# A change to a kernel

A Trainium2 kernel in raw Bass. Each change is traced through the code before it is run; then its result is given, and at the end why.

## The inputs

The reference program's inputs, by name, type and shape:

~~~text
x: float32 [64, 64, 128]
ctx_1024: float32 [64, 64, 128]
L0_attn_Wq: float32 [128, 64]
L0_attn_Wk: float32 [128, 16]
L0_attn_Wv: float32 [128, 32]
L0_attn_Wp: float32 [128, 128]
L0_attn_bp: float32 [128]
L0_xattn_igate_kernel: float32 [384, 8]
L0_xattn_igate_bias: float32 [8]
L0_xattn_fgate_kernel: float32 [384, 8]
L0_xattn_fgate_bias: float32 [8]
L0_xattn_outnorm_weight: float32 [8, 16]
L0_ffn_ternary_weight: int32 [128, 128]
L0_ffn_bias: float32 [128]
L0_ffn_act_scale: float32 []
L1_attn_Wqkv_w: float32 [384, 128]
L1_attn_Wqkv_b: float32 [384]
L1_attn_out_w: float32 [128, 128]
L1_attn_out_b: float32 [128]
L1_xattn_w_q: float32 [128, 128]
L1_xattn_b_q: float32 [128]
L1_xattn_w_k: float32 [128, 128]
L1_xattn_b_k: float32 [128]
L1_xattn_w_v: float32 [128, 128]
L1_xattn_b_v: float32 [128]
L1_xattn_w_o: float32 [128, 128]
L1_xattn_b_o: float32 [128]
L1_ffn_Wg: float32 [8, 128]
L1_ffn_W1: float32 [8, 341, 128]
L1_ffn_W2: float32 [8, 341, 128]
L1_ffn_W3: float32 [8, 128, 341]
~~~

## The kernel

This version passes the check below. Parts that the changes do not touch are left out, as marked.

~~~python
from contextlib import ExitStack
import concourse.bass as bass
from concourse import mybir
ALU = mybir.AluOpType
ACT = mybir.ActivationFunctionType
AX = mybir.AxisListType
F32 = mybir.dt.float32
BF16 = mybir.dt.bfloat16
U32 = mybir.dt.uint32
P = 128
SEQ = 64
TPC = 4
CW = TPC * P
NCH = 8
NT = NCH * TPC
HALVES = 2
# ... lines 17 to 19 left out
FMAX = 3.4028234663852886e38
NEXP = 8
HID = 341
HCS = [114, 114, 113]
HO = [0, 114, 228]
C_ID, C_MB, C_ONE, C_CUM, C_PV, C_SEL, C_DEL, C_RST, C_HALF, C_IOTA = 0, 128, 130, 162, 290, 418, 674, 682, 810, 842
C_N = 850
W_Q, W_CQ, W_K, W_CK, W_V, W_BV, W_O, W_BO, W_N = 0, 256, 512, 768, 896, 1024, 1152, 1408, 1536
# ... lines 28 to 35 left out
class Chain:
    def __init__(self, eng, sem):
        self.eng, self.sem, self.base, self.n = eng, sem, 0, 0
    def at(self, base):
        self.base, self.n = base, 0
    def link(self, ins):
        ins.then_inc(self.sem, 1)
        self.n += 1
        self.eng.wait_ge(self.sem, self.base + self.n)
def over_chunks(eng, chain, lens, prologue, body, epilogue=None):
    first, each = lens
    if chain:
        chain.at(0)
    prologue()
    body(0, 0, True)
    if chain:
        assert chain.n == first, (chain.n, first)
    with eng.Fori(0, (NCH - 2) // 2) as it:
        for u in range(2):
            if chain:
                chain.at(it * (2 * each) + (u * each + first))
            body(it * 2 + (1 + u), (1 + u) % 2, True)
            if chain:
                assert chain.n == each, (chain.n, each)
    if chain:
        chain.at((NCH - 2) * each + first)
    body(NCH - 1, (NCH - 1) % 2, False)
    if epilogue:
        epilogue()
def behind(c, u, i, lag, steps, what):
    k = i - lag
    if k >= 0:
        what(c * steps + k, u, k)
    elif not is_first(c):
# ... lines 70 to 78 stand in the diff
        self.steps = reps * TPC
        self.on_dve = ("k0", "k1", "v", "q0", "q1") if first else ("v",) if reps > 1 else ("v", "q1")
        self.phases = ["x"] + (["ctx"] if first else []) + ["k0", "k1", "v", "q0", "q1"]
        if reps > 1:
            self.slots = {(0, 1): "x", (1, 0): "k0", (2, 1): "out", (3, 0): "k1", (4, 0): "v", (5, 0): "q0", (6, 0): "q1"}
# ... lines 84 to 95 left out
        self.orders = {"first": order(False, True), "mid": order(True, True), "last": order(True, False)}
# ... lines 97 to 104 left out
    def prep(self, c, phase):
        if is_first(c):
            return self.phases.index(phase)
        return self.use(c - 1, phase)
    def tail(self):
        return self.base(NCH - 1) + len(self.orders["last"])
def decoder(nc, x_in, ctx_in, c32, c16, attn_w, ml_w, ffn_w, ffn_t, ffn_s, moe_g, moe_w1, moe_w2, moe_w3, out):
# ... lines 112 to 114 left out
    with ExitStack() as stack:
        def sb(name, shape, dt=F32):
            return stack.enter_context(nc.sbuf_tensor(name, shape, dt))
        def sem(name):
            return stack.enter_context(nc.semaphore(name))
        cst = sb("cst", [P, C_N])
        cmask = sb("cmask", [P, 256], BF16)
        wts = [sb(f"wts{i}", [P, W_N]) for i in range(3)]
        mlw = sb("mlw", [P, 48 + 16 + P])
        ffw = sb("ffw", [P, P + 1])
        fft = sb("fft", [P, P], mybir.dt.int32)
        fftf = sb("fftf", [P, P])
        ffT = sb("ffT", [P, P])
        scl = sb("scl", [P, 8])
        mog = sb("mog", [P, NEXP])
        w3 = sb("w3", [HCS[0], 3 * NEXP * P])
        xres = sb("xres", [P, NT, P])
        ctxT = sb("ctxT", [P, NT * P])
        xs = sb("xs", [P, 2, CW])
# ... lines 134 to 136 left out
        kbd = [sb(f"kbd{i}", [P, HALVES, 8, CW]) for i in range(2)]
        vbd = sb("vbd", [P, 2, TPC, 8, 32])
        vm = sb("vm", [P, 2, TPC, 4, 66])
        work = sb("work", [P, 8 * CW])
        abd = q[:, :, :, :].rearrange("p u h k -> p u (h k)").rearrange("p u (b a k) -> p u b a k", b=2, a=8)
        gT = sb("gT", [P, 2 * P])
# ... lines 143 to 148 left out
        mv = sb("mv", [P, NT, 2])
        rstd = sb("rstd", [P, NT])
        gate = sb("gate", [P, NT, NEXP])
        psS = [stack.enter_context(nc.psum_tensor(f"psS{i}", [P, 2 * CW], F32)) for i in range(2)]
        psT = stack.enter_context(nc.psum_tensor("psT", [P, 2 * CW], F32))
        psV = stack.enter_context(nc.psum_tensor("psV", [P, CW], F32))
        psX = stack.enter_context(nc.psum_tensor("psX", [P, CW], F32))
        ident = cst[:, C_ID:C_ID + P]
# ... lines 157 to 164 left out
        ZEROED = 4
        pre = cols(320, 64).rearrange("p (t g) -> p t g", t=TPC)
        fabs = cols(384, 32).rearrange("p (t g) -> p t g", t=TPC)
        flog = cols(416, 32).rearrange("p (t g) -> p t g", t=TPC)
        lf = cols(448, 32).rearrange("p (t g) -> p t g", t=TPC)
        cum = cols(480, 32)
# ... lines 171 to 183 left out
        def head(a):
            return spread(a.unsqueeze(2), [P, 32, 16])
        def hid(par, p):
            return work[:, (3 * par + p) * CW:(3 * par + p + 1) * CW]
        def sil(par):
# ... lines 189 to 200 stand in the diff
        S = {}
        for st in stages:
            S[st.name] = {k: sem(f"{st.name}_{k}") for k in (
                "x_in0", "x_in1", "staged", "x_norm", "x_kept", "mix_full", "mix_free", "k_spread0", "k_spread1", "score", "shifted", "prob",
                "recip", "scaled", "turned", "turned_out", "ctx_full", "ctx_done", "stat", "rstd", "dve")}
        M = {k: sem(f"m_{k}") for k in (
            "x_norm", "x_kept", "mix_full", "mix_free", "k_spread0", "k_spread1", "gate_abs", "gate_exp", "gate_ln", "gate_lf",
            "score", "decay", "prod", "turned", "turned_out", "ctx_full", "ctx_done", "nm", "enm", "a_up", "cum_up",
            "pool", "summed", "stat", "rstd", "dve", "var")}
# ... lines 210 to 226 stand in the diff
                s = S[st.name]
                need(sp, s["score"], c * (2 * st.steps) - 2 * st.steps)
                sp.wait_ge(s["mix_free"], st.prep(c, "k1") + 1)
                for hh in range(8):
                    rows = slice(16 * hh, 16 * hh + 16)
                    sp.dma_start(kbd[u][rows, :, hh, :], kd[rows, u, :, :]).then_inc(s[f"k_spread{u}"], 16)
            def load(st, c, u):
                s = S[st.name]
                if not (isinstance(c, int) and c < 2):
                    sp.wait_ge(s["mix_full"], st.prep(c - 2, "ctx") + 1)
                    sp.wait_ge(s["x_kept"], c * 2 - 2)
                sp.dma_start(xs[:, u, :].rearrange("p (n d) -> p n d", n=TPC),
                             x_t[:, bass.ts(c, TPC), :]).then_inc(s[f"x_in{u}"], 16)
                sp.dma_start(raw[u], ctx_t[:, bass.ts(c, TPC), :]).then_inc(s[f"x_in{u}"], 16)
# ... lines 241 to 246 stand in the diff
            keys(st, 1, 1)
            load(st, 3, 1)
            keys(st, 2, 0)
            with sp.Fori(0, (NCH - 4) // 2) as it:
                for u in range(2):
# ... lines 252 to 254 left out
            sp.wait_ge(S["a0"]["score"], 2 * stages[0].steps * NCH)
            def ml_keys(c, u):
                need(sp, M["score"], (c - 1) * TPC)
                for h in range(8):
                    rows = slice(16 * h, 16 * h + 16)
                    sp.dma_start(kbd[u][rows, 0, h, :], ctxT[rows, bass.ts(c, CW)]).then_inc(M[f"k_spread{u}"], 16)
            sp.wait_ge(S["a0"]["mix_free"], stages[0].prep(NCH - 1, "ctx") + 1)
            over_chunks(sp, None, (0, 0), lambda: ml_keys(0, 0),
                        lambda c, u, more: ml_keys(c + 1, 1 - u) if more else None)
            for st, before, n in ((stages[1], M["score"], NCH * TPC), (stages[2], S["a1"]["score"], 2 * stages[1].steps * NCH)):
                sp.wait_ge(before, n)
                over_chunks(sp, None, (0, 0), lambda: keys(st, 0, 0),
                            lambda c, u, more: keys(st, c + 1, 1 - u) if more else None)
            sp.wait_ge(S["a2"]["score"], 2 * stages[2].steps * NCH)
            sp.dma_start(w1v, moe_w1).then_inc(G["w_in"], 16)
            sp.dma_start(w2v, moe_w2).then_inc(G["w_in"], 16)
            def store(c):
                sp.wait_ge(G["normed"], c + 1)
                sp.dma_start(out_t[:, bass.ts(c, TPC), :],
                             xres[:, bass.ts(c, TPC), :]).then_inc(G["stored"], 16)
            with sp.Fori(0, NCH) as c:
                store(c)
# ... lines 277 to 285 stand in the diff
                                ALU.pow).then_inc(done, 1)
            def keep(c, u, s, bias):
                g.wait_ge(s["x_norm"], c + 1)
                dst = xres[:, bass.ts(c, TPC), :]
                src = xs[:, u, :].rearrange("p (n d) -> p n d", n=TPC)
                if bias is None:
                    g.tensor_copy(dst, src).then_inc(s["x_kept"], 1)
                else:
                    g.tensor_tensor(dst, src, spread(bias.unsqueeze(1), [P, TPC, P]), ALU.add).then_inc(s["x_kept"], 1)
            def stage(c, u, dst, free, done):
# ... lines 296 to 301 stand in the diff
                def prologue():
                    if st.first:
                        keep_first(0, 0)
                    else:
                        if st.kv_ctx:
                            stage(0, 0, ctx_st, None, s["staged"])
                        keep(0, 0, s, bias)
                def keep_first(c, u):
                    g.wait_ge(s[f"x_in{u}"], of_parity(c, u, 32))
                    g.tensor_tensor(xres[:, bass.ts(c, TPC), :], xs[:, u, :].rearrange("p (n d) -> p n d", n=TPC),
                                    spread(bias.unsqueeze(1), [P, TPC, P]), ALU.add).then_inc(s["x_kept"], 2)
                def divide(n, i):
                    g.wait_ge(s["recip"], n + 1)
                    for h in range(HALVES):
                        p = prob[i % 2][:, h * CW:(h + 1) * CW].rearrange("p (a k) -> p a k", a=8)
                        g.tensor_tensor(p, p, spread(recip[i % 2][:, 8 * h:8 * h + 8].unsqueeze(2), [P, 8, SEQ]),
                                        ALU.mult).then_inc(s["scaled"], 1)
                def body(c, u, more):
                    for i in range(st.steps):
                        behind(c, u, i, 1, st.steps, lambda n, uu, k: divide(n, k))
                        if i == 0 and more:
                            if st.first:
                                keep_first(c + 1, 1 - u)
                            else:
                                if st.kv_ctx:
                                    stage(c + 1, 1 - u, ctx_st, None if is_first(c) else (s["mix_full"], st.base(c)), s["staged"])
# ... lines 328 to 333 stand in the diff
                over_chunks(g, None, (0, 0), prologue, body, epilogue)
            attention(stages[0], wts[0])
            chain = Chain(g, M["pool"])
            def ml_finish(c, u):
                hb3 = tmp[:, u, :].rearrange("p (g d) -> p g d", g=32)
# ... lines 339 to 343 left out
                g.wait_ge(M["x_kept"], c + 1)
                g.tensor_tensor(xres[:, bass.ts(c, TPC), :], h3, xres[:, bass.ts(c, TPC), :], ALU.add).then_inc(M["summed"], 1)
# ... lines 346 to 352 left out
            g.wait_ge(S["a0"]["mix_free"], stages[0].prep(NCH - 1, "ctx") + 1)
            for u in range(2):
                g.wait_ge(S["a0"][f"k_spread{u}"], 128 * NCH // 2)
            over_chunks(g, chain, (0, 3), lambda: [stage(0, 0, kvst, None, M["a_up"]), keep(0, 0, M, None)],
                        ml_body, lambda: ml_finish(NCH - 1, 1))
            def ff_body(c, u, more):
                if more:
                    keep(c + 1, 1 - u, F, ffw[:, 0:P])
                rstd_of(c, F["stat"], F["rstd"])
# ... lines 362 to 376 stand in the diff
                return mm
            def values(src, wv):
                for t in range(TPC):
                    for h2 in range(2):
# ... lines 381 to 385 left out
            def attention(st, wt):
                s = S[st.name]
                def prepare(c, u, ph):
                    need(pe, s["mix_free"], st.prep(c, ph))
                    if ph == "x":
                        if st.first:
                            pe.wait_ge(s[f"x_in{u}"], of_parity(c, u, 32))
                        else:
                            pe.wait_ge(s["x_norm"], c + 1)
                        mm = turn_chunk(u, xs[:, u, :])
# ... lines 396 to 401 stand in the diff
                    else:
                        if st.kv_ctx:
                            pe.wait_ge(s["staged"], c + 1)
                        mm = values(ctx_st[u] if st.kv_ctx else xT[:, u, :], wt[:, W_V:W_V + P])
                    mm.then_inc(s["mix_full"], 1)
                def score(c, u, i):
# ... lines 408 to 422 left out
                    for h in range(HALVES):
                        if i == 0:
                            pe.wait_ge(s["mix_free"], st.prep(c, f"q{h}") + 1)
# ... lines 426 to 480 left out
            def ml_prepare(c, u, ph):
                n = c * NP_ + MP.index(ph)
                need(pe, M["mix_free"], n)
                if ph == "x":
                    pe.wait_ge(M["x_norm"], c + 1)
                    mm = turn_chunk(u, xs[:, u, :])
                elif ph == "v":
                    mm = values(kvst[u], cst[:, C_PV:C_PV + P])
                elif ph == "pre":
                    pe.wait_ge(M["a_up"], c + 1)
                    for t in range(TPC):
                        o = psX[:, t * 16:(t + 1) * 16]
                        pe.matmul(o, xT[:, u, t * P:(t + 1) * P], mlw[:, 0:16], start=True, stop=False)
                        mm = pe.matmul(o, kvst[u][:, t * P:(t + 1) * P], mlw[:, 16:32], start=False, stop=True)
                elif ph == "cum":
                    pe.wait_ge(M["gate_lf"], c + 1)
                    mm = pe.matmul(psX[:, 0:32], cst[:, C_CUM:C_CUM + P], lf.rearrange("p t g -> p (t g)"), start=True, stop=True)
                elif ph == "a":
                    mm = pe.transpose(psX[0:32, 0:P], agate, ident)
                else:
                    mm = pe.transpose(psX[:, 0:P], gT[:, P:2 * P], ident)
                mm.then_inc(M["mix_full"], 1)
            def ml_score(c, u, t):
                n = c * TPC + t
# ... lines 505 to 511 stand in the diff
                dec = bank[:, CW:2 * CW].rearrange("p (a k) -> p a k", a=8)
                m = cmask[:, P + SEQ:P + 2 * SEQ]
                for b in range(2):
                    o = t * P + b * SEQ
                    pe.matmul(bank[b * SEQ:(b + 1) * SEQ, 0:CW].rearrange("p (a k) -> p a k", a=8),
                              xT[:, u, o:o + SEQ], kbd[u][:, 0, :, o:o + SEQ], start=True, stop=True,
                              skip_group_check=True)
# ... lines 519 to 525 stand in the diff
                mm = pe.matmul(dec, ident, spread(negM[u][:, t, :].unsqueeze(2), [P, 8, SEQ]), start=False, stop=True,
                          skip_group_check=True)
                mm.then_inc(M["score"], 1)
            def ml_turn(n, t):
                pe.wait_ge(M["prod"], n + 1)
# ... lines 531 to 541 left out
            def ml_body(c, u, more):
                for i in range(TPC):
# ... lines 544 to 547 left out
                    behind(c, u, i, 2, TPC, ml_mix)
                    if more and (i, 1) in MSLOT:
                        ml_prepare(c + 1, 1 - u, MSLOT[i, 1])
            def ml_epilogue():
                n = NCH * TPC
# ... lines 553 to 559 stand in the diff
                    pe.wait_ge(F["quant"], c - 1)
                for t in range(TPC):
# ... lines 562 to 574 stand in the diff
            def g_turn(c, u):
                pe.wait_ge(G["x_norm"], c + 1)
                if not (isinstance(c, int) and c < 2):
                    pe.wait_ge(G["x_up"], (c - 1) * 2)
                for t in range(TPC):
# ... lines 580 to 592 stand in the diff
            def hidden(c, k, first):
                e, p = divmod(k, 3)
                n = c * NU + k
                m = HCS[p]
                if not (first and k < 2):
                    pe.wait_ge(G["hid"], n - 1)
                w = e * HID + HO[p]
                rhs = ctxT[:, bass.ts(c, CW)]
                pe.matmul(psS[k % 2][0:m, 0:CW], w1v[:, w:w + m], rhs, start=True, stop=True).then_inc(G["h1"], 1)
                pe.matmul(psS[k % 2][0:m, CW:2 * CW], w2v[:, w:w + m], rhs, start=True, stop=True).then_inc(G["h2"], 1)
            def down(c, e, first):
                n = c * NEXP + e
                pe.wait_ge(G["hid"], c * NU + 3 * e + 3)
# ... lines 606 to 624 left out
        def _(act):
            def attention(st, wt):
                s = S[st.name]
                def prepare(c, u, ph):
# ... lines 629 to 631 left out
                    if ph == "x":
                        ins = act.copy(xT[:, u, :], psX[:, :])
                    elif ph == "ctx":
                        ins = act.copy(ctxT[:, bass.ts(c, CW)], psX[:, :])
                    elif ph[0] == "k":
# ... lines 637 to 640 left out
                        ins = act.activation(kd[:, u, h, :], psX[:, :], ACT.Identity, bias=wt[:, o:o + 1])
                    else:
                        h = int(ph[1])
                        for b in range(2):
                            o = W_CQ + (h * 2 + b) * SEQ
                            ins = act.activation(
# ... lines 647 to 661 left out
                def context(n, u, i):
                    t = i % TPC
                    act.wait_ge(s["ctx_full"], n + 1)
                    for b in range(2):
                        o = t * P + b * SEQ
                        ins = act.activation(q[:, u, :, o:o + SEQ],
# ... lines 668 to 690 left out
            def ml_prepare(c, u, ph):
                n = c * NP_ + MP.index(ph)
                if ph == "x":
                    act.wait_ge(M["mix_full"], n + 1)
                    act.copy(xT[:, u, :], psX[:, :]).then_inc(M["mix_free"], 1)
                elif ph == "pre":
                    act.wait_ge(M["gate_abs"], c + 1)
                    act.activation(flog, fabs, ACT.Exp).then_inc(M["gate_exp"], 1)
                    act.wait_ge(M["gate_exp"], c + 1)
                    act.activation(flog, flog, ACT.Ln, bias=1.0).then_inc(M["gate_ln"], 1)
                elif ph == "m":
                    act.wait_ge(M["nm"], c + 1)
                    act.activation(enm[u], enm[u], ACT.Exp).then_inc(M["enm"], TPC)
# ... lines 704 to 708 left out
            def ml_decay(c, t):
                n = c * TPC + t
                act.wait_ge(M["score"], n + 1)
                if not (is_first(c) and t < 2):
                    act.wait_ge(M["turned"], n - 1)
                act.activation(prob[t % 2][:, 0:CW], psS[t % 2][:, CW:2 * CW], ACT.Exp).then_inc(M["decay"], 1)
            def ml_body(c, u, more):
# ... lines 716 to 722 stand in the diff
                        lambda: ml_turned(NCH * TPC - 1, 3, False))
            attention(stages[1], wts[1])
            attention(stages[2], wts[2])
            def g_body(c, u):
                act.wait_ge(G["x_turned"], c + 1)
                act.copy(xT[:, u, :], psS[u][:, 0:CW]).then_inc(G["x_up"], 1)
                act.copy(ctxT[:, bass.ts(c, CW)], psS[u][:, 0:CW]).then_inc(G["x_up"], 1)
# ... lines 730 to 734 left out
            act.wait_ge(G["shift"], 1)
            act.activation(gate[:, :, :], gate[:, :, :], ACT.Exp).then_inc(G["exp"], 1)
            NU = NEXP * 3
            def sils(c, first):
                for k in range(NU):
                    n = c * NU + k
                    m = HCS[k % 3]
                    act.wait_ge(G["h1"], n + 1)
                    if not (first and k < 2):
                        act.wait_ge(G["hid"], n - 1)
                    act.activation(sil(k % 2)[0:m, :], psS[k % 2][0:m, 0:CW], ACT.Silu).then_inc(G["sil"], 1)
            sils(0, True)
            with act.Fori(1, NCH) as c:
# ... lines 748 to 770 stand in the diff
                if not (isinstance(c, int) and c < 2):
                    dve.wait_ge(s["x_kept"], c - 1)
                for t in range(TPC):
                    n = c * TPC + t
                    ins = dve.tensor_scalar(xs[:, u, t * P:(t + 1) * P], xres[:, n, :], mv[:, n, 0:1],
                                            rstd[:, bass.ts(n, 1)], ALU.subtract, ALU.mult)
                ins.then_inc(s["x_norm"], 1)
            def moments(chain, c, done):
                alone(dve)
                for t in range(TPC):
                    ins = dve.bn_stats(stats[:, t, :], xres[:, c * TPC + t, :])
                chain.link(ins)
                alone(dve)
                for t in range(TPC):
                    ins = dve.bn_aggr(mvs[:, t, :], stats[:, t, :])
                chain.link(ins)
                dve.tensor_scalar(mv[:, bass.ts(c, TPC), 0], mvs[:, :, 0], 0.0, None, ALU.add)
                dve.tensor_scalar(mv[:, bass.ts(c, TPC), 1], mvs[:, :, 1], LN_EPS, None, ALU.add).then_inc(done, 1)
            def values_out(u, wv, s):
                src = psX[:, :].rearrange("p (t b j d) -> p t b j d", t=TPC, b=2, j=8)
                for h2 in range(2):
                    rows = slice(h2 * SEQ, (h2 + 1) * SEQ)
                    for b in range(2):
                        o = h2 * 16 + b * 8
                        bv = wv[rows, h2 * SEQ:(h2 + 1) * SEQ].rearrange("p (j d) -> p j d", j=8)
                        ins = dve.tensor_tensor(vbd[rows, u, :, :, o:o + 8], src[rows, :, b, :, :],
                                                spread(bv.unsqueeze(1), [SEQ, TPC, 8, DH]), ALU.add)
                ins.then_inc(s["mix_free"], 1)
            def attention(st, wt, prev):
                s = S[st.name]
                chain = Chain(dve, s["dve"])
                def prepare(c, u, ph):
# ... lines 803 to 815 left out
                    elif ph[0] == "q":
                        h = int(ph[1])
                        for b in range(2):
                            o = W_CQ + (h * 2 + b) * SEQ
                            cq = wt[:, o:o + SEQ]
                            ins = dve.scalar_tensor_tensor(
# ... lines 822 to 827 left out
                def shift(c, i):
                    sc = psS[i % 2][:, :].rearrange("p (h k) -> p h k", h=16)
                    for h in range(HALVES):
                        dve.wait_ge(s["score"], c * (2 * st.steps) + (2 * i + h + 1))
                        ins = dve.tensor_reduce(rmax[i % 2][:, 8 * h:8 * h + 8], sc[:, 8 * h:8 * h + 8, :], AX.X, ALU.max)
# ... lines 833 to 839 left out
                def residual(c, use):
                    dve.wait_ge(s["x_kept"], c * 2 + 2 if st.first else c + 1)
                    dve.wait_ge(s["mix_full"], use + 1)
                    dve.tensor_tensor(xres[:, bass.ts(c, TPC), :], psX[:, :].rearrange("p (n d) -> p n d", n=TPC),
                                      xres[:, bass.ts(c, TPC), :], ALU.add).then_inc(s["mix_free"], 1)
                    dve.wait_ge(s["mix_free"], use + 1)
# ... lines 846 to 860 left out
                def epilogue():
                    total(NCH * st.steps - 1, st.steps - 1)
                    residual(NCH - 1, st.tail())
                over_chunks(dve, chain, (2 * st.steps - 1, 2 * st.steps + 2),
# ... lines 865 to 876 stand in the diff
                    normalise(c, u, M, S["a0"]["rstd"])
                if ph == "lf":
                    dve.wait_ge(M["gate_ln"], c + 1)
                    dve.scalar_tensor_tensor(lf, pre[:, :, 8:16], 0.0, flog, ALU.min, ALU.subtract).then_inc(M["gate_lf"], 1)
                if ph in ("norm", "lf", "x"):
                    return
                dve.wait_ge(M["mix_full"], n + 1)
                if ph == "v":
                    src = psX[:, :].rearrange("p (t b j d) -> p t b j d", t=TPC, b=2, j=4)
                    for h2 in range(2):
                        rows = slice(h2 * SEQ, (h2 + 1) * SEQ)
                        for b in range(2):
                            o = h2 * 32 + b * 16
                            ins = dve.tensor_copy(vm[rows, u, :, :, o:o + 16], src[rows, :, b, :, :])
                    ins.then_inc(M["mix_free"], 1)
                elif ph == "pre":
                    dve.tensor_tensor(pre, psX[:, 0:64].rearrange("p (t g) -> p t g", t=TPC),
                                      spread(mlw[:, 48:64].unsqueeze(1), [P, TPC, 16]), ALU.add).then_inc(M["mix_free"], 1)
                    dve.wait_ge(M["mix_free"], n + 1)
                    dve.scalar_tensor_tensor(fabs, pre[:, :, 8:16], -1.0, pre[:, :, 8:16], ALU.mult, ALU.min).then_inc(M["gate_abs"], 1)
                elif ph == "cum":
                    chain.link(dve.tensor_copy(cum, psX[:, 0:32]))
                    dve.tensor_tensor(agate.rearrange("p (t g) -> p t g", t=TPC), pre[:, :, 0:8],
                                      cum.rearrange("p (t g) -> p t g", t=TPC), ALU.subtract).then_inc(M["mix_free"], 1)
                elif ph == "a":
                    chain.link(dve.tensor_copy(aT, psX[0:32, 0:P]))
                    chain.link(dve.tensor_tensor_scan(MT, cst[0:32, C_RST:C_RST + P], aT, 0.0, ALU.add, ALU.max))
                    a4 = aT.rearrange("p (b k) -> p b k", b=2).unsqueeze(2)
                    d4 = cst[0:32, C_DEL:C_DEL + 8].unsqueeze(1).unsqueeze(3)
                    dve.tensor_tensor(abd[0:32, u, :, :, :], spread(a4, [32, 2, 8, SEQ]), spread(d4, [32, 2, 8, SEQ]),
                                      ALU.mult).then_inc(M["mix_free"], 1)
                else:
                    dve.tensor_scalar(negM[u], psX[:, 0:32].rearrange("p (t g) -> p t g", t=TPC), -1.0, None,
                                      ALU.mult).then_inc(M["mix_free"], 1)
                    dve.wait_ge(M["mix_free"], n + 1)
                    dve.tensor_tensor(enm[u], negM[u], cum.rearrange("p (t g) -> p t g", t=TPC), ALU.subtract)\
                       .then_inc(M["nm"], 1)
            def ml_ctx(n, u, t):
# ... lines 915 to 925 left out
                for b in range(2):
                    rows = slice(b * SEQ, (b + 1) * SEQ)
                    src = pv[rows, :, 0:64].rearrange("p j (h b d) -> p j h b d", h=2, b=2)[:, :, :, b, :]
                    rec = nrm[rows, :].rearrange("p (j h) -> p j h", j=4).unsqueeze(3)
                    ins = dve.tensor_tensor(hb[rows, t, :, :].rearrange("p (j h) d -> p j h d", j=4), src,
                                            spread(rec, [SEQ, 4, 2, 16]), ALU.mult)
                ins.then_inc(M["ctx_done"], 1)
            def ml_heads(c, u):
# ... lines 934 to 940 left out
                chain.link(dve.tensor_reduce(hvar, sq3, AX.X, ALU.add))
                dve.tensor_scalar(hvar, hvar, 1.0 / 16, 1e-6, ALU.mult, ALU.add).then_inc(M["var"], 1)
            def ml_moments(c):
                dve.wait_ge(M["summed"], c + 1)
# ... lines 945 to 956 stand in the diff
                    if more and (i, 1) in MSLOT:
                        ml_prepare(c + 1, 1 - u, MSLOT[i, 1])
                    if i == 1 and not is_first(c):
# ... lines 960 to 976 stand in the diff
                chain.link(dve.tensor_scalar(qn, qn, -ROUND, 127.0, ALU.add, ALU.min))
# ... lines 978 to 991 stand in the diff
            def g_norm(c, u):
# ... lines 993 to 1003 stand in the diff
            def each(a):
                return spread(a.unsqueeze(2), [P, NT, NEXP])
            def g_body(c, u, more):
                if more:
                    g_norm(c + 1, 1 - u)
                dve.wait_ge(G["logit"], c + 1)
                dve.tensor_copy(gl[:, bass.ts(c, TPC), :], psX[:, 0:32].rearrange("p (t g) -> p t g", t=TPC))\
                   .then_inc(G["logit_up"], 1)
            over_chunks(dve, None, (0, 0), lambda: g_norm(0, 0), g_body)
            dve.wait_ge(G["logit_up"], NCH)
            chain.link(dve.tensor_reduce(gm, gl, AX.X, ALU.max))
            chain.link(dve.tensor_tensor(g1, gl, each(gm), ALU.is_equal))
            dve.tensor_tensor(gate[:, :, :], gl, each(gm), ALU.subtract).then_inc(G["shift"], 1)
# ... lines 1017 to 1026 left out
            dve.wait_ge(G["exp"], 1)
            chain.link(dve.tensor_tensor(g1, g1, gate[:, :, :], ALU.mult))
            chain.link(dve.tensor_reduce(gn, g1, AX.X, ALU.add))
            chain.link(dve.reciprocal(gn, gn))
            chain.link(dve.tensor_tensor(gate[:, :, :], g1, each(gn), ALU.mult))
            NU = NEXP * 3
            fin = Chain(dve, G["fin"])
# ... lines 1034 to 1040 stand in the diff
                        ins = dve.scalar_tensor_tensor(xres[:, n, :], psT[:, (e % 2) * CW + t * P:(e % 2) * CW + (t + 1) * P],
                                                       gate[:, n, e:e + 1], xres[:, n, :], ALU.mult, ALU.add)
                    ins.then_inc(G["taken"], 1)
                for k in range(NU):
                    n = c * NU + k
                    e, p = divmod(k, 3)
                    m = HCS[p]
                    dve.wait_ge(G["sil"], n + 1)
                    dve.wait_ge(G["h2"], n + 1)
                    if p == 0 and not (first and e < 2):
                        dve.wait_ge(G["out"], c * NEXP + e - 1)
                    dve.tensor_tensor(hid(e % 2, p)[0:m, :], sil(k % 2)[0:m, :], psS[k % 2][0:m, CW:2 * CW],
                                      ALU.mult).then_inc(G["hid"], 1)
# ... lines 1054 to 1058 left out
                dve.wait_ge(G["rstd"], c + 1)
                for t in range(TPC):
                    n = c * TPC + t
                    ins = dve.tensor_scalar(xres[:, n, :], xres[:, n, :], mv[:, n, 0:1], rstd[:, bass.ts(n, 1)],
# ... lines 1063 to 1069 left out
def kernel(**inputs):
# ... lines 1071 to 1124 left out
    ffw = np.zeros((P, P + 1), f32)
# ... lines 1126 to 1147 left out
    w3 = np.zeros((HCS[0], NEXP, 3, P), f32)
# ... lines 1149 to 1167 left out
~~~

## The check

Each version is built for the chip and then run in the instruction-level simulator with its race detector on. The run must end, and the outputs must be finite and agree with the reference within bounds. A version can fail by a data race, a semaphore race, a deadlock, NaN or inf, wrong values, a read of memory that it has not written, or a refusal by the build. The simulator fills memory that was never written with NaN and refuses most reads of bytes that still belong to an earlier tile.

## Change 1, to the kernel above

~~~diff
--- before.py
+++ after.py
@@ -70,9 +70,9 @@
         what(c * steps + k, 1 - u, k + steps)
 def is_first(c):
     return isinstance(c, int) and c == 0
-MP = ["x", "pre", "cum", "v", "a", "m"]
+MP = ["x", "pre", "cum", "a", "v", "m"]
 NP_ = len(MP)
-MSLOT = {(0, 1): "x", (1, 0): "pre", (2, 0): "cum", (2, 1): "v", (3, 0): "a", (3, 1): "m"}
+MSLOT = {(0, 0): "x", (0, 1): "pre", (1, 1): "cum", (2, 0): "a", (2, 1): "v", (3, 0): "m"}
 class Attn:
     def __init__(self, name, reps, scale, mask, kv_ctx, first):
         self.name, self.reps, self.scale, self.mask, self.kv_ctx, self.first = name, reps, scale, mask, kv_ctx, first
@@ -189,12 +189,14 @@
             return work[:, (6 + par) * CW:(7 + par) * CW]
         kvst = [kd[:, i, 0, :] for i in range(2)]
         ctx_st = [vm[:, i, :, :, :].rearrange("p t j k -> p (t j k)")[:, 0:CW] for i in range(2)]
+        w_first = sem("w_first")
         w_in = sem("w_in")
         zeroed = sem("zeroed")
         scaled = sem("scaled")
-        scl_done = sem("scl_done")
+        scl_done, scl_up = sem("scl_done"), sem("scl_up")
+        w_scaled = sem("w_scaled")
         tern_f, tern_T = sem("tern_f"), sem("tern_T")
-        N_W = 16 * 11
+        N_W = 16 * 8
         stages = [Attn("a0", 1, 0.5, 1, False, True),
                   Attn("a1", 3, 8 ** -0.5, 0, False, False),
                   Attn("a2", 1, 8 ** -0.5, None, True, False)]
@@ -210,17 +212,15 @@
         F = {k: sem(f"f_{k}") for k in (
             "x_norm", "x_kept", "x_turned", "quant", "out", "taken", "stat", "rstd", "dve")}
         G = {k: sem(f"g_{k}") for k in (
-            "x_norm", "x_turned", "x_up", "logit", "logit_up", "shift", "exp", "w_in", "h1", "sil", "h2", "hid",
+            "x_norm", "x_kept", "x_turned", "x_up", "logit", "logit_up", "shift", "exp", "w_in", "h1", "sil", "h2", "hid",
             "out", "taken", "var", "rstd", "dve", "normed", "stored", "fin")}
         block = stack.enter_context(nc.Block())
         def alone(dve):
             dve.memset(spare[:, 0:1], 0.0)
         @block.sync
         def _(sp):
-            for dst, src in ((cst, c32), (wts[0], attn_w[0]), (cmask, c16), (wts[1], attn_w[1]), (wts[2], attn_w[2]), (mlw, ml_w), (ffw, ffn_w),
-                             (fft, ffn_t), (mog, moe_g), (w3, moe_w3)):
-                sp.dma_start(dst[:, :], src).then_inc(w_in, 16)
-            sp.dma_start(scl[:, 0:1], ffn_s).then_inc(w_in, 16)
+            for dst, src in ((cst, c32), (wts[0], attn_w[0]), (cmask, c16)):
+                sp.dma_start(dst[:, :], src).then_inc(w_first, 16)
             raw = [vm[:, i, :, :, :].rearrange("p t j k -> p (t j k)")[:, 0:CW].rearrange("p (n d) -> p n d", n=TPC)
                    for i in range(2)]
             def keys(st, c, u):
@@ -241,6 +241,9 @@
             st = stages[0]
             load(st, 0, 0)
             load(st, 1, 1)
+            for dst, src in ((wts[1], attn_w[1]), (wts[2], attn_w[2]), (mlw, ml_w), (ffw, ffn_w), (fft, ffn_t), (mog, moe_g), (w3, moe_w3)):
+                sp.dma_start(dst[:, :], src).then_inc(w_in, 16)
+            sp.dma_start(scl[:, 0:1], ffn_s).then_inc(w_in, 16)
             sp.wait_ge(zeroed, ZEROED)
             keys(st, 0, 0)
             load(st, 2, 0)
@@ -277,9 +280,9 @@
             sp.wait_ge(G["stored"], 16 * NCH)
         @block.gpsimd
         def _(g):
-            for ap in (kbd[0][:, :, :, :], vbd[:, :, :, :, :], gT[:, :]):
+            for ap in (vbd[:, :, :, :, :], gT[:, :], kbd[1][:, :, :, :]):
                 g.memset(ap, 0.0).then_inc(zeroed, 1)
-            g.wait_ge(w_in, N_W)
+            g.wait_ge(w_first, 48)
             def rstd_of(c, stat, done):
                 g.wait_ge(stat, c + 1)
                 g.tensor_tensor(rstd[:, bass.ts(c, TPC)], mv[:, bass.ts(c, TPC), 1], cst[:, C_HALF:C_HALF + TPC],
@@ -296,6 +299,18 @@
                 if free is not None:
                     g.wait_ge(*free)
                 g.tensor_copy(dst[u], ctxT[:, bass.ts(c, CW)]).then_inc(done, 1)
+            def later_operands():
+                g.wait_ge(w_in, N_W)
+                for i in (1, 2):
+                    g.tensor_scalar(wts[i][:, W_K:W_V], wts[i][:, W_K:W_V], stages[i].scale, None, ALU.mult).then_inc(scaled, 1)
+                g.tensor_tensor(mlw[:, 16:32], mlw[:, 16:32], mlw[:, 32:48], ALU.add).then_inc(scaled, 1)
+                g.tensor_scalar(fftf[:, :], fft[:, :], -1.0, None, ALU.add).then_inc(tern_f, 1)
+                g.wait_ge(S["a0"]["mix_full"], stages[0].prep(NCH - 1, "ctx") + 1)
+                g.memset(vm[:, :, :, :, :], 0.0).then_inc(M["cum_up"], 1)
+                g.wait_ge(M["cum_up"], 1)
+                for h2 in range(2):
+                    g.memset(vm[h2 * SEQ:(h2 + 1) * SEQ, :, :, :, 64 + h2], 1.0).then_inc(M["cum_up"], 1)
+                g.wait_ge(M["cum_up"], 3)
             def attention(st, wt):
                 s = S[st.name]
                 bias = wt[:, W_BO:W_BO + P]
@@ -328,6 +343,8 @@
                                 keep(c + 1, 1 - u, s, bias)
                         if i == 3 and not is_first(c):
                             rstd_of(c - 1, s["stat"], s["rstd"])
+                    if st.first and not more:
+                        later_operands()
                 def epilogue():
                     divide(NCH * st.steps - 1, st.steps - 1)
                     rstd_of(NCH - 1, s["stat"], s["rstd"])
@@ -362,15 +379,13 @@
             over_chunks(g, None, (0, 0), lambda: keep(0, 0, F, ffw[:, 0:P]), ff_body)
             attention(stages[1], wts[1])
             attention(stages[2], wts[2])
+            over_chunks(g, None, (0, 0), lambda: keep(0, 0, G, None),
+                        lambda c, u, more: keep(c + 1, 1 - u, G, None) if more else None)
             with g.Fori(0, NCH) as c:
                 rstd_of(c, G["var"], G["rstd"])
         @block.tensor
         def _(pe):
-            pe.wait_ge(w_in, N_W)
-            pe.wait_ge(zeroed, ZEROED)
-            pe.wait_ge(tern_f, 1)
-            pe.transpose(psV[:, 0:P], fftf[:, :], ident).then_inc(tern_T, 1)
-            pe.wait_ge(scaled, 6)
+            pe.wait_ge(w_first, 48)
             def turn_chunk(u, src):
                 for t in range(TPC):
                     mm = pe.transpose(psX[:, t * P:(t + 1) * P], src[:, t * P:(t + 1) * P], ident)
@@ -396,6 +411,8 @@
                     elif ph == "ctx":
                         mm = turn_chunk(u, ctx_st[u])
                     elif ph[0] in "kq":
+                        if st.first and ph[0] == "k" and is_first(c):
+                            pe.wait_ge(w_scaled, 1)
                         w = (W_K if ph[0] == "k" else W_Q) + P * int(ph[1])
                         src = ctxT[:, bass.ts(c, CW)] if st.kv_ctx and ph[0] == "k" else xT[:, u, :]
                         mm = pe.matmul(psX[:, :], wt[:, w:w + P], src, start=True, stop=True)
@@ -505,7 +522,7 @@
                 if not (isinstance(c, int) and c == 0 and t < 2):
                     pe.wait_ge(M["prod"], n - 1)
                 if t == 0:
-                    pe.wait_ge(M["mix_free"], (c + 1) * NP_ - 1)
+                    pe.wait_ge(M["mix_free"], (c + 1) * NP_ - 2)
                     pe.wait_ge(M[f"k_spread{u}"], of_parity(c, u, 128))
                 bank = psS[t % 2]
                 qk = bank[:, 0:CW]
@@ -519,7 +536,7 @@
                 pe.matmul(dec, cmask[:, 0:P], spread(m.unsqueeze(1), [P, 8, SEQ]), start=True, stop=False, skip_group_check=True)
                 for b in range(2):
                     pe.matmul(bank[b * SEQ:(b + 1) * SEQ, CW:2 * CW].rearrange("p (a k) -> p a k", a=8),
-                              cst[:, C_SEL + t * SEQ:C_SEL + (t + 1) * SEQ], abd[:, u, b, :, :], start=False, stop=False,
+                              cst[0:32, C_SEL + t * SEQ:C_SEL + (t + 1) * SEQ], abd[0:32, u, b, :, :], start=False, stop=False,
                               skip_group_check=True)
                 if t == 0:
                     pe.wait_ge(M["mix_free"], (c + 1) * NP_)
@@ -553,7 +570,11 @@
                 ml_turn(n - 1, 3)
                 ml_mix(n - 2, 1, 2)
                 ml_mix(n - 1, 1, 3)
+            pe.wait_ge(scaled, 3)
             over_chunks(pe, None, (0, 0), lambda: [ml_prepare(0, 0, ph) for ph in MP], ml_body, ml_epilogue)
+            pe.wait_ge(tern_f, 1)
+            pe.wait_ge(M["mix_free"], NCH * NP_)
+            pe.transpose(psX[:, 0:P], fftf[:, :], ident).then_inc(tern_T, 1)
             def ff_turn(c, u):
                 pe.wait_ge(F["x_norm"], c + 1)
                 if not (isinstance(c, int) and c < 2):
@@ -562,13 +583,13 @@
                     mm = pe.transpose(psS[u][:, t * P:(t + 1) * P], xs[:, u, t * P:(t + 1) * P], ident)
                 mm.then_inc(F["x_turned"], 1)
             def ff_body(c, u, more):
-                if more:
-                    ff_turn(c + 1, 1 - u)
                 pe.wait_ge(F["quant"], c + 1)
                 need(pe, F["taken"], c)
                 for t in range(TPC):
                     mm = pe.matmul(psV[:, t * P:(t + 1) * P], xT[:, u, t * P:(t + 1) * P], ffT[:, :], start=True, stop=True)
                 mm.then_inc(F["out"], 1)
+                if more:
+                    ff_turn(c + 1, 1 - u)
             over_chunks(pe, None, (0, 0), lambda: ff_turn(0, 0), ff_body)
             attention(stages[1], wts[1])
             attention(stages[2], wts[2])
@@ -580,13 +601,13 @@
                     mm = pe.transpose(psS[u][:, t * P:(t + 1) * P], xs[:, u, t * P:(t + 1) * P], ident)
                 mm.then_inc(G["x_turned"], 1)
             def g_body(c, u, more):
-                if more:
-                    g_turn(c + 1, 1 - u)
-                pe.wait_ge(G["x_up"], (c + 1) * 2)
+                pe.wait_ge(G["x_up"], c * 2 + 1)
                 need(pe, G["logit_up"], c)
                 for t in range(TPC):
                     mm = pe.matmul(psX[:, t * NEXP:(t + 1) * NEXP], xT[:, u, t * P:(t + 1) * P], mog[:, :], start=True, stop=True)
                 mm.then_inc(G["logit"], 1)
+                if more:
+                    g_turn(c + 1, 1 - u)
             over_chunks(pe, None, (0, 0), lambda: g_turn(0, 0), g_body)
             NU = NEXP * 3
             pe.wait_ge(G["w_in"], 32)
@@ -716,7 +737,7 @@
                 for i in range(TPC):
                     ml_decay(c, i)
                     behind(c, u, i, 1, TPC, lambda n, uu, k: ml_turned(n, k, is_first(c) and k < 2))
-                    for ph in (("x",), ("pre",), (), ("m",))[i]:
+                    for ph in (("x", "pre"), (), (), ("m",))[i]:
                         if more:
                             ml_prepare(c + 1, 1 - u, ph)
             over_chunks(act, None, (0, 0), lambda: [ml_prepare(0, 0, ph) for ph in MP], ml_body,
@@ -748,23 +769,9 @@
                 sils(c, False)
         @block.vector
         def _(dve):
-            dve.memset(kbd[1][:, :, :, :], 0.0).then_inc(zeroed, 1)
-            dve.wait_ge(w_in, N_W)
-            for i, st in enumerate(stages):
-                dve.tensor_scalar(wts[i][:, W_K:W_V], wts[i][:, W_K:W_V], st.scale, None, ALU.mult).then_inc(scaled, 1)
-            dve.tensor_tensor(mlw[:, 16:32], mlw[:, 16:32], mlw[:, 32:48], ALU.add).then_inc(scaled, 1)
-            dve.tensor_scalar(fftf[:, :], fft[:, :], -1.0, None, ALU.add).then_inc(tern_f, 1)
-            scale, finite = Chain(dve, scl_done), scl[:, 3:4]
-            scale.link(dve.memset(scl[:, 1:3], 0.0))
-            scale.link(dve.tensor_scalar(scl[:, 4:5], scl[:, 0:1], 1e-5, None, ALU.max))
-            scale.link(dve.reciprocal(scl[:, 5:6], scl[:, 4:5]))
-            scale.link(dve.tensor_scalar(scl[:, 6:7], scl[:, 4:5], FMAX, None, ALU.is_le))
-            scale.link(dve.tensor_tensor(finite, scl[:, 0:1], scl[:, 0:1], ALU.is_equal))
-            scale.link(dve.tensor_tensor(finite, finite, scl[:, 6:7], ALU.mult))
-            scale.link(dve.copy_predicated(scl[:, 1:2], finite.bitcast(U32), scl[:, 4:5]))
-            dve.copy_predicated(scl[:, 2:3], finite.bitcast(U32), scl[:, 5:6]).then_inc(scaled, 1)
-            dve.wait_ge(tern_T, 1)
-            dve.tensor_copy(ffT[:, :], psV[:, 0:P]).then_inc(scaled, 1)
+            dve.memset(kbd[0][:, :, :, :], 0.0).then_inc(zeroed, 1)
+            dve.wait_ge(w_first, 48)
+            dve.tensor_scalar(wts[0][:, W_K:W_V], wts[0][:, W_K:W_V], stages[0].scale, None, ALU.mult).then_inc(w_scaled, 1)
             dve.wait_ge(zeroed, ZEROED)
             def normalise(c, u, s, prev):
                 dve.wait_ge(prev, c + 1)
@@ -865,12 +872,6 @@
                             lambda: [prepare(0, 0, ph) for ph in ["norm"] + st.phases], body, epilogue)
             attention(stages[0], wts[0], None)
             chain = Chain(dve, M["dve"])
-            dve.wait_ge(S["a0"]["mix_full"], stages[0].prep(NCH - 1, "ctx") + 1)
-            dve.memset(q[:, :, :, :], 0.0)
-            dve.memset(vm[:, :, :, :, :], 0.0).then_inc(M["cum_up"], 1)
-            dve.wait_ge(M["cum_up"], 1)
-            for h2 in range(2):
-                dve.memset(vm[h2 * SEQ:(h2 + 1) * SEQ, :, :, :, 64 + h2], 1.0)
             def ml_prepare(c, u, ph):
                 n = c * NP_ + MP.index(ph) if ph in MP else None
                 if ph == "norm":
@@ -945,12 +946,14 @@
                 moments(chain, c, M["stat"])
             def ml_body(c, u, more):
                 for i in range(TPC):
-                    if more and i in (0, 2):
-                        ml_prepare(c + 1, 1 - u, "lf" if i else "norm")
+                    if more and i == 0:
+                        ml_prepare(c + 1, 1 - u, "norm")
                     n = c * TPC + i
                     dve.wait_ge(M["decay"], n + 1)
                     dve.scalar_tensor_tensor(prob[i % 2][:, 0:CW], psS[i % 2][:, 0:CW], 0.25, prob[i % 2][:, 0:CW],
                                              ALU.mult, ALU.mult).then_inc(M["prod"], 1)
+                    if more and i == 1:
+                        ml_prepare(c + 1, 1 - u, "lf")
                     if more and (i, 0) in MSLOT:
                         ml_prepare(c + 1, 1 - u, MSLOT[i, 0])
                     behind(c, u, i, 2, TPC, ml_ctx)
@@ -960,17 +963,31 @@
                         ml_heads(c - 1, 1 - u)
                     if i == 3 and not is_first(c):
                         ml_moments(c - 1)
+            def ff_weights():
+                dve.wait_ge(w_in, N_W)
+                scale, finite = Chain(dve, scl_done), scl[:, 3:4]
+                scale.link(dve.memset(scl[:, 1:3], 0.0))
+                scale.link(dve.tensor_scalar(scl[:, 4:5], scl[:, 0:1], 1e-5, None, ALU.max))
+                scale.link(dve.reciprocal(scl[:, 5:6], scl[:, 4:5]))
+                scale.link(dve.tensor_scalar(scl[:, 6:7], scl[:, 4:5], FMAX, None, ALU.is_le))
+                scale.link(dve.tensor_tensor(finite, scl[:, 0:1], scl[:, 0:1], ALU.is_equal))
+                scale.link(dve.tensor_tensor(finite, finite, scl[:, 6:7], ALU.mult))
+                scale.link(dve.copy_predicated(scl[:, 1:2], finite.bitcast(U32), scl[:, 4:5]))
+                dve.copy_predicated(scl[:, 2:3], finite.bitcast(U32), scl[:, 5:6]).then_inc(scl_up, 1)
+                dve.wait_ge(scl_up, 1)
+                dve.wait_ge(tern_T, 1)
+                dve.tensor_copy(ffT[:, :], psX[:, 0:P])
             def ml_epilogue():
                 ml_ctx(NCH * TPC - 2, 1, 2)
                 ml_ctx(NCH * TPC - 1, 1, 3)
                 ml_heads(NCH - 1, 1)
+                ff_weights()
                 ml_moments(NCH - 1)
             over_chunks(dve, chain, (3 + 3 + 8, 3 + 16 + 5 + 2),
-                        lambda: [ml_prepare(0, 0, ph) for ph in ("norm", "x", "pre", "lf", "cum", "v", "a", "m")],
+                        lambda: [ml_prepare(0, 0, ph) for ph in ("norm", "x", "pre", "lf", "cum", "a", "v", "m")],
                         ml_body, ml_epilogue)
             chain = Chain(dve, F["dve"])
-            def ff_prepare(c, u):
-                normalise(c, u, F, M["rstd"])
+            def ff_quantise(c, u):
                 dve.wait_ge(F["x_turned"], c + 1)
                 qn = tmp[:, u, :]
                 chain.link(dve.tensor_scalar(qn, psS[u][:, 0:CW], scl[:, 2:3], ROUND, ALU.mult, ALU.add))
@@ -978,14 +995,16 @@
                 dve.tensor_scalar(xT[:, u, :], qn, -127.0, scl[:, 1:2], ALU.max, ALU.mult).then_inc(F["quant"], 1)
             def ff_body(c, u, more):
                 if more:
-                    ff_prepare(c + 1, 1 - u)
+                    normalise(c + 1, 1 - u, F, M["rstd"])
                 dve.wait_ge(F["x_kept"], c + 1)
                 dve.wait_ge(F["out"], c + 1)
                 dve.tensor_tensor(xres[:, bass.ts(c, TPC), :], psV[:, :].rearrange("p (n d) -> p n d", n=TPC),
                                   xres[:, bass.ts(c, TPC), :], ALU.add).then_inc(F["taken"], 1)
                 dve.wait_ge(F["taken"], c + 1)
                 moments(chain, c, F["stat"])
-            over_chunks(dve, chain, (2 + 2 + 2, 2 + 2), lambda: ff_prepare(0, 0), ff_body)
+                if more:
+                    ff_quantise(c + 1, 1 - u)
+            over_chunks(dve, chain, (2 + 2 + 2, 2 + 2), lambda: [normalise(0, 0, F, M["rstd"]), ff_quantise(0, 0)], ff_body)
             attention(stages[1], wts[1], F["rstd"])
             attention(stages[2], wts[2], S["a1"]["rstd"])
             chain = Chain(dve, G["dve"])
@@ -993,11 +1012,10 @@
                 dve.wait_ge(S["a2"]["rstd"], c + 1)
                 if not (isinstance(c, int) and c < 2):
                     dve.wait_ge(G["x_turned"], c - 1)
+                    dve.wait_ge(G["x_kept"], c - 1)
                 for t in range(TPC):
                     n = c * TPC + t
-                    dve.tensor_scalar(xs[:, u, t * P:(t + 1) * P], xres[:, n, :], mv[:, n, 0:1],
-                                      rstd[:, bass.ts(n, 1)], ALU.subtract, ALU.mult)
-                    ins = dve.tensor_scalar(xres[:, n, :], xres[:, n, :], mv[:, n, 0:1],
+                    ins = dve.tensor_scalar(xs[:, u, t * P:(t + 1) * P], xres[:, n, :], mv[:, n, 0:1],
                                             rstd[:, bass.ts(n, 1)], ALU.subtract, ALU.mult)
                 ins.then_inc(G["x_norm"], 1)
             iota = spread(cst[:, C_IOTA:C_IOTA + 8].unsqueeze(1), [P, NT, NEXP])
@@ -1034,7 +1052,9 @@
             def expert_chunk(c, first):
                 def take(e):
                     dve.wait_ge(G["out"], c * NEXP + e + 1)
-                    if not (first and e == 0):
+                    if first and e == 0:
+                        dve.wait_ge(G["x_kept"], NCH)
+                    else:
                         dve.wait_ge(G["taken"], c * NEXP + e)
                     for t in range(TPC):
                         n = c * TPC + t
~~~

### Trace

1. The diff, hunk by hunk:
 - `MP` swaps "v" and "a"; `MSLOT` moves the mLSTM phases.
 - New semaphores `w_first`, `scl_up`, `w_scaled`; `N_W` = 128; `G["x_kept"]` is new.
 - SP splits the operand loads into three on `w_first` and eight on `w_in`.
 - GpSimd zeroes vbd, gT, kbd[1] and waits for `w_first`; `later_operands` scales wts[1], wts[2], mlw, makes fftf and fills vm.
 - GpSimd gains a `keep` loop on G.
 - PE loses its start waits, gains `w_scaled`; `ml_score` waits `(c + 1) * NP_ - 2` and contracts 32 rows; the fftf transpose goes to psX.
 - PE `ff_body` and `g_body` turn after their matmuls; the router wait becomes `c * 2 + 1`.
 - ACT runs "pre" at i = 0.
 - DVE zeroes kbd[0], drops the memsets of q and vm, moves "lf", gains `ff_weights`, splits quantising, normalises only xs in `g_norm`, and waits `G["x_kept"]` in `take`.

2. Load counts. `w_first` gets 3 x 16 = 48, and the waits ask for 48. `w_in` gets seven tensors plus scl, 8 x 16 = 128. `zeroed` gets 3 from GpSimd and 1 from DVE, matching 4.

3. Does PE read kbd or vbd unordered without `zeroed`? SP passes `sp.wait_ge(zeroed, ZEROED)` before `keys(st, 0, 0)`, and scores follow `k_spread`. vbd reaches PE through DVE, which still waits `zeroed`. The scaled wts[0] keys are behind `pe.wait_ge(w_scaled, 1)`, and DVE reads its key bias behind PE's `mix_full`. Ordered.

4. Later weights: GpSimd waits 128, then makes `scaled` 3. PE waits 3 before the ML part, so mlw, mog, w3 and the later wts are ordered for PE, and for DVE and ACT through `mix_full`. ffw is read by GpSimd, which waited itself. scl is behind DVE's own `w_in` wait.

5. vm: can DVE's "v" write precede the GpSimd fill? The fill ends with `g.wait_ge(M["cum_up"], 3)` (1 + 2 increments). Only after that does GpSimd stage kvst and raise `a_up`; PE "pre" waits `a_up`, and "v" follows on PE. DVE waits its `mix_full`. The raw ctx loads are finished by the wait for chunk 7's ctx transpose. Closed.

6. The q memset is gone. DVE writes `abd[0:32, u, ...]`, and PE now reads `abd[0:32, u, b, :, :]` against `cst[0:32, ...]`. No unwritten row enters. Both b matmuls use the same starting row, and their outputs start at partitions 0 and 64, so they are not different row tiles.

7. ML phases. With order x, pre, cum, a, v, m, "a" has index 3, so `(c + 1) * 6 - 2` = 4 for c = 0 covers it; the later wait of 6 covers negM and v. In a middle chunk ACT does decay 0, the previous turn, x, pre; DVE does prod 0, ctx, pre. PE supplies the turn, x, the mix, then pre. At i = 1 DVE makes prod 1, then lf from gate_ln; PE's cum waits gate_lf. At i = 2 come a and v; at i = 3 DVE's m precedes its ctx 1, as PE's slot 0 does. No cycle appears on the printed lines. The exact free wait of kvst is in left-out lines. The 3 + 3 + 8 and 26 links do not change.

8. Ternary weights: PE waits `tern_f` and mix_free 48 (8 x 6), transposes into psX, and DVE copies after `tern_T`. The ffT copy has no increment, but quant comes later on DVE, a strict FIFO by the Trainium skill's PSUM page, and has chained waits before it. The next psX write is behind a1's `x_norm`, so it is ordered too.

9. FF: prologue quantise 2 + moments 2 + quantise 2 = 6; each later body 4. Both match `lens`. PE writes psS[1-u] after quant c + 1, which covers the DVE read of chunk c - 1. DVE writes xT[1-u] after out c + 1. No overlap.

10. G keep: `g_norm(2)` waits x_kept 1, which frees xs[0]. `take(0)` of chunk 0 waits x_kept 8, covering every xres copy. The count holds for a middle chunk, since c - 1 is exactly the chunks up to c - 2.

11. Router. ACT does `act.copy(xT[:, u, :], psS[u][:, 0:CW]).then_inc(G["x_up"], 1)` and then `act.copy(ctxT[:, bass.ts(c, CW)], psS[u][:, 0:CW]).then_inc(G["x_up"], 1)`. For c = 0 PE waits 1, enough for xT[0]. `g_turn(2)` waits `(c - 1) * 2` = 2, which frees psS[0]; `g_turn(7)` waits 12, covering chunk 5 in psS[1]. Inside the loop both banks are safe.

12. What remains after the last trip? For c = 7, u = 1, PE waits 15: the first copy of chunk 7. The second copy, which raises x_up to 16, still may be reading psS[1][:, 0:CW]. `more` is false, so no turn waits further. The old wait was 16.

13. Does something else order that copy before the next PE write of psS[1]? Next PE has `pe.wait_ge(G["w_in"], 32)`, whose DMAs depend only on a2's scores. Then `hidden(0, k, first)`: `if not (first and k < 2)` skips the hid wait for k = 0 and k = 1. k = 0 writes psS[0], whose last ACT read is number 14. k = 1 writes `psS[k % 2][0:m, 0:CW]` = psS[1], partitions 0 to 113, the very bank the sixteenth copy reads. The sil increments that would prove ACT got past it are not waited for before k = 1. PE issue order says nothing about ACT. The expert loop's driver is left out; on the printed lines no x_up wait of 16 exists.

14. Timing makes the copy likely to end while k = 0 runs, so values may survive, but no semaphore orders the two. The Trainium skill's PSUM page asks for a semaphore guard by bank and quadrant. A race detector working from ordering should report it on any schedule.

15. Weighing: the vm and weight moves close by a_up and scaled, and the phase order closes. The unordered pair is ACT's last ctxT copy reading psS[1] against PE's hidden matmul k = 1 of chunk 0. The forecast is a data race there; a hidden wait in the left-out driver is the only escape.

Verdict before the run: it fails with a data race (chance of passing: 14 in 100).

### Result

The version failed with a data race.

~~~text
PsumBankConflict: PSUM bank conflict (core 0): PE WRITE(psS1) and the earlier Activation READ(psS1) both use PSUM bank 2, partitions 0-31, and nothing orders them: the earlier instruction is Activation instruction #864 and engine PE is only synchronized with Activation instructions through #863.
Prior Instruction I-7194 : ACT TensorCopy out=[dt.float32@ctxT_set+3584:[[4096, 128], [1, 512]]] in=[dt.float32@psS1_set:[[1024, 128], [1, 512]]]  update:S[g_x_up]++1
Current Instruction I-5470 :  PE Matmult out=[dt.float32@psS1_set:[[1024, 114], [1, 512]]] in=[dt.float32@ctxT_set:[[4096, 128], [1, 512]], dt.float32@kbd0_set+114:[[8192, 128], [1, 114]]] start_tensor_calc=True stop_tensor_calc=True tile_size=(128, 128) tile_position=(0, 0)  update:S[g_h1]++1
~~~

## Trying a fix

Steps 12 and 13 found this. Activation #864 is the `ctxT` copy at +3584, chunk 7, raising `g_x_up` to 16; PE is ordered only through #863. The message's PE write uses `kbd0_set+114`, so k = 1. One `x_up` wait of 16 before the experts keeps the earlier router start.

~~~diff
--- before.py
+++ after.py
@@ -612,4 +612,5 @@
             NU = NEXP * 3
             pe.wait_ge(G["w_in"], 32)
+            pe.wait_ge(G["x_up"], NCH * 2)
             def hidden(c, k, first):
                 e, p = divmod(k, 3)
~~~

Eight router chunks raise `x_up` twice each, so the count ends at 16 and is reached only after ACT's last copy. PE has already issued `g_turn(7)`, the only input that copy still needs, so no cycle arises. The wait covers both `psS[1]` and the `ctxT` chunk 7 operand. The remaining risk is a second fault in the expert part, such as the new `G["x_kept"]` order in `take`, whose counts agree on the printed lines. Chance of passing: 90 in 100.

The patched version passed the check.

The run confirms that the wait of 16 closes the race and that no second fault was hidden behind it in this check; the patched version was not run on a chip. It cures the fault and keeps the earlier router start. Standing before k = 0, it gives up that matmul's overlap with the last `ctxT` copy, since psS[0] needs only 14. A wait of 16 placed in `hidden` before k = 1 of chunk 0 would order the pair without holding k = 0; that version was not run.

## Why change 1 failed

Two engines on one PSUM bank and quadrant need an order: the Trainium skill's PSUM page says the hardware does not arbitrate, an overlap raises `PSUM_COLLISION`, and colliding reads mostly return wrong data. A run on a chip can therefore give wrong values; whether these two overlap in time was not run. Before the change, `pe.wait_ge(G["x_up"], (c + 1) * 2)` in `g_body` protected these lines.

The trace in hindsight. Steps 11 to 13 decided it. Step 9's "each later body 4" is loose: the last body has `more` false, quantises nothing and makes only 2 links, which `over_chunks` does not assert. Step 1 says that `later_operands` scales mlw; its line adds `mlw[:, 32:48]` to `mlw[:, 16:32]`.

The first result settles step 13's doubt about the left-out driver: nothing in it orders the pair. Step 7 left the kvst free wait to unseen lines; the patched version passes with the same phase order, so the check found no fault there. Step 14's guess that the copy likely ends in time was not tested.

To carry over. When a wait is lowered to an earlier count, list each access that the later increments released, and find what still orders it. Look past the last trip, where a wait of the following trip no longer comes, to the next phase's first accesses of the same memory, which in PSUM means the same bank and quadrant.
